# A change to a kernel

A Trainium2 kernel in raw Bass. Each change is traced through the code before it is run; then its result is given, and at the end why.

## The inputs

The reference program's inputs, by name, type and shape:

~~~text
x: float32 [16, 128, 128]
ctx_1024: float32 [16, 128, 128]
L0_attn_Wq: float32 [128, 128]
L0_attn_bq: float32 [128]
L0_attn_Wk: float32 [128, 128]
L0_attn_bk: float32 [128]
L0_attn_Wv: float32 [128, 128]
L0_attn_bv: float32 [128]
L0_attn_Wo: float32 [128, 128]
L0_attn_bo: float32 [128]
L0_xattn_Wq: float32 [128, 128]
L0_xattn_Wk: float32 [128, 128]
L0_xattn_Wv: float32 [128, 128]
L0_xattn_bv: float32 [128]
L0_xattn_Wo: float32 [128, 128]
L0_xattn_bo: float32 [128]
L0_ffn_router_w1: float32 [128, 128]
L0_ffn_router_w2: float32 [128, 16]
L0_ffn_w1: float32 [16, 128, 256]
L0_ffn_w2: float32 [16, 128, 256]
L0_ffn_w3: float32 [16, 256, 128]
~~~

## The kernel

This version passes the check below.

~~~python
import numpy as np
import concourse.bass as bass
from concourse import mybir
from contextlib import ExitStack
B, S, D = 16, 128, 128
H, HD = 16, 8
E, CAP, F = 16, 32, 256
HT = 4
NG = B // HT
MT = F // 128
EPS = 1e-5
MASKED = -1e30
RSQRT_MAGIC = 1597463007
NEWTON = 3
C_ID, C_HM, C_IOTA = 0, 128, 128 + H
C_END = C_IOTA + CAP
WQ, WK, WV, WO, XQ, XK, XV, XO, RW1 = range(9)
BV, BO, XBV, XBO = range(4)
def constants():
    c = np.zeros((128, C_END), np.float32)
    c[:, C_ID:C_ID + 128] = np.eye(128)
    p = np.arange(128)
    c[:, C_HM:C_HM + H] = (p[:, None] // HD == np.arange(H)) * np.float32(HD ** -0.5)
    c[:, C_IOTA:C_IOTA + CAP] = np.arange(CAP)
    own = np.zeros((128, HT), np.float32)
    own[p, (p // HD) % HT] = 1.0
    q, k = p[:, None], p[None, :]
    causal = np.where(k <= q, 0.0, MASKED)
    strict = np.where((k < q) | ((q == 0) & (k == 0)), 0.0, MASKED)
    return np.concatenate([c, own], 1), np.stack([np.eye(128), causal, strict], 1).astype(np.float32)
def decoder_kernel(nc, x, ctx_t, consts, masks, weights, bias_cols, bias_rows, rw2, w1, w2, w3, out):
    f32, bf16, i32 = mybir.dt.float32, mybir.dt.bfloat16, mybir.dt.int32
    ALU, ACT, AX = mybir.AluOpType, mybir.ActivationFunctionType, mybir.AxisListType
    ctx = ExitStack()
    with ctx:
        def sb(name, shape, dt=f32):
            return ctx.enter_context(nc.sbuf_tensor(name, shape, dt))
        def ps(name, shape):
            return ctx.enter_context(nc.psum_tensor(name, shape, f32))
        def sem(name):
            return ctx.enter_context(nc.semaphore(name))
        resid = sb("resid", [128, B, 128])
        kv = sb("kv", [128, 4 * B * 128])
        qt = kv[:, 0:2048].rearrange("p (b q) -> p b q", b=B)
        kt = kv[:, 2048:4096].rearrange("p (b k) -> p b k", b=B)
        vt = kv[:, 4096:6144].rearrange("p (b k) -> p b k", b=B)
        work = sb("work", [128, 8192])
        cst = sb("cst", [128, C_END + HT])
        maskf = sb("maskf", [128, 3, 128])
        ident = cst[:, C_ID:C_ID + 128]
        head_mask = cst[:, C_HM:C_HM + H]
        iota = cst[:, C_IOTA:C_IOTA + CAP]
        own = cst[:, C_END:C_END + HT]
        ident_b = sb("ident_b", [128, 128], bf16)
        mask_b = [sb(f"mask_b{i}", [128, HT, 128], bf16) for i in range(2)]
        wt = sb("wt", [128, 9, 128])
        wo_own = [sb(f"wo_own{i}", [128, HT, 128]) for i in range(2)]
        bcol = sb("bcol", [128, 2])
        brow = sb("brow", [128, 4, 128])
        rw2p = sb("rw2p", [128, 32])
        keys_bd = [work[:, 2048 * r:2048 * r + 2048].rearrange("p (h k) -> p h k", h=H) for r in range(2)]
        queries = [sb(f"queries{r}", [128, 128]) for r in range(2)]
        values = [sb(f"values{r}", [128, 128]) for r in range(2)]
        probs = [work[:, 4096 + 1024 * u:5120 + 1024 * u].rearrange("p (h k) -> p h k", h=8) for u in (0, 1)]
        probs_t = [work[:, 6144 + 512 * i:6656 + 512 * i] for i in range(4)]
        neg_max = [sb(f"neg_max{u}", [128, 8]) for u in range(2)]
        sums = [sb(f"sums{r}", [128, H]) for r in range(2)]
        rec_small = sb("rec_small", [128, H])
        rec = [sb(f"rec{r}", [128, HT, 4, 32]) for r in range(2)]
        rec_t = [sb(f"rec_t{r}", [128, HT, 128]) for r in range(2)]
        heads = [sb(f"heads{r}", [128, HT, 128]) for r in range(2)]
        bn6 = sb("bn6", [128, B, 6])
        mv = sb("mv", [128, B, 2])
        var = sb("var", [128, B])
        rs = sb("rs", [128, B])
        tmp = sb("tmp", [128, B])
        rsi = sb("rsi", [128, B], i32)
        normed4 = sb("normed4", [128, HT, 128])
        normed4_t = sb("normed4_t", [128, HT, 128])
        ctx4 = sb("ctx4", [128, HT, 128])
        hid = sb("hid", [128, HT, 128])
        hid_e = sb("hid_e", [128, HT, 128])
        lneg = sb("lneg", [128, 1])
        zsum = sb("zsum", [128, 1])
        probs_e = sb("probs_e", [128, 128])
        left = sb("left", [128, 128])
        top = sb("top", [128, CAP])
        tsum = sb("tsum", [128, 1])
        picked = sb("picked", [128, 128])
        place = sb("place", [128, 2, 128])
        ones = sb("ones", [128, 128])
        place_t = sb("place_t", [128, 2, 128])
        sel = [sb(f"sel{r}", [128, E, CAP]) for r in range(2)]
        selw = [sb(f"selw{r}", [128, E, CAP]) for r in range(2)]
        scatter = sb("scatter", [128, B, 4, 128])
        exp_in = kv[:, :].rearrange("p (e b c) -> p e b c", e=E, b=B)
        exp_out = work[:, :].rearrange("p (b m d) -> p b m d", b=B, m=4)
        exp_out_g = work[:, :].rearrange("p (g b m d) -> p g b m d", g=NG, b=HT, m=4)
        w1s = [sb(f"w1s{r}", [128, F]) for r in range(2)]
        w2s = [sb(f"w2s{r}", [128, F]) for r in range(2)]
        w3s = [sb(f"w3s{r}", [128, MT, 128]) for r in range(2)]
        gate_s = [sb(f"gate_s{m}", [128, 512]) for m in range(MT)]
        act_s = [sb(f"act_s{r}", [128, MT, 512]) for r in range(2)]
        y_s = [sb(f"y_s{r}", [128, NG, 128]) for r in range(2)]
        score_p = ps("score_p", [128, 4, HT, 128])
        turn_p = [ps(f"turn_p{i}", [128, HT, 128]) for i in range(2)]
        heads_p = ps("heads_p", [128, HT, 128])
        aux_p = ps("aux_p", [128, HT, 128])
        banks = [score_p[:, i] for i in range(4)] + [turn_p[0][:], turn_p[1][:], heads_p[:], aux_p[:]]
        s_x = sem("s_x")
        s_const = sem("s_const")
        s_ctx = sem("s_ctx")
        s_dve_const = sem("s_dve_const")
        s_pool_const = sem("s_pool_const")
        s_n4 = sem("s_n4")
        s_n4t = sem("s_n4t")
        s_n4c = sem("s_n4c")
        s_qp = sem("s_qp")
        s_kp = sem("s_kp")
        s_vp = sem("s_vp")
        s_qk_out = sem("s_qk_out")
        s_v_out = sem("s_v_out")
        s_biased = sem("s_biased")
        s_keys = sem("s_keys")
        s_q = sem("s_q")
        s_v = sem("s_v")
        s_scored = sem("s_scored")
        s_maxed = sem("s_maxed")
        s_exped = sem("s_exped")
        s_rec = sem("s_rec")
        s_rec_turned = sem("s_rec_turned")
        s_rec_copied = sem("s_rec_copied")
        s_turned = sem("s_turned")
        s_turn_copied = sem("s_turn_copied")
        s_mixed = sem("s_mixed")
        s_heads = sem("s_heads")
        s_projected = sem("s_projected")
        s_added = sem("s_added")
        s_r1 = sem("s_r1")
        s_r1e = sem("s_r1e")
        s_r1d = sem("s_r1d")
        s_r1s = sem("s_r1s")
        s_lg = sem("s_lg")
        s_lm = sem("s_lm")
        s_le = sem("s_le")
        s_place = sem("s_place")
        s_pt = sem("s_pt")
        s_pc = sem("s_pc")
        s_sel = sem("s_sel")
        s_selw = sem("s_selw")
        s_gat = sem("s_gat")
        s_gc = sem("s_gc")
        s_st = sem("s_st")
        s_sc = sem("s_sc")
        s_w = [sem(f"s_w{r}") for r in range(2)]
        s_gate = sem("s_gate")
        s_value = sem("s_value")
        s_silu = sem("s_silu")
        s_act = sem("s_act")
        s_y = sem("s_y")
        s_yc = sem("s_yc")
        s_yd = [sem(f"s_yd{r}") for r in range(2)]
        s_comb = sem("s_comb")
        s_fin = sem("s_fin")
        s_out = sem("s_out")
        CONSTS = 16 * 6
        block = ctx.enter_context(nc.Block())
        JOBS = 2 * B
        PREPS = JOBS // HT
        def at_least(n, least):
            return not isinstance(n, int) or n >= least
        def steps(engine, step, slot):
            step(0)
            with engine.Fori(1, 3) as k:
                step(k, SELF)
            step(3)
            step(4)
            with engine.Fori(5, 7) as k:
                step(k, CROSS)
            step(7)
            slot(JOBS, 0, k=PREPS)
            slot(JOBS + 1, 1, k=PREPS)
        SELF, CROSS = 0, 1
        def kind_of(n, kind):
            return kind if not isinstance(n, int) else SELF if n < B else CROSS
        @block.sync
        def _(sp):
            for g in range(NG):
                sp.dma_start(resid[:, HT * g:HT * g + HT, :],
                             x[HT * g:HT * g + HT].rearrange("b s d -> s b d")).then_inc(s_x, 16)
                if g == 0:
                    sp.dma_start(cst[:], consts).then_inc(s_const, 16)
                    sp.dma_start(wt[:], weights).then_inc(s_const, 16)
                    sp.dma_start(maskf[:], masks).then_inc(s_const, 16)
                    sp.dma_start(bcol[:], bias_cols).then_inc(s_const, 16)
                    sp.dma_start(brow[:], bias_rows).then_inc(s_const, 16)
            sp.wait_ge(s_pool_const, 1)
            sp.dma_start(rw2p[:, 0:E], rw2).then_inc(s_const, 16)
            sp.dma_start(ctx4[:], ctx_t[0]).then_inc(s_ctx, 16)
            with sp.Fori(1, NG) as g:
                sp.wait_ge(s_vp, g + NG)
                sp.dma_start(ctx4[:], ctx_t[g]).then_inc(s_ctx, 16)
            def load(e, r):
                sp.dma_start(w1s[r][:], w1[e]).then_inc(s_w[r], 16)
                sp.dma_start(w2s[r][:], w2[e]).then_inc(s_w[r], 16)
                sp.dma_start(w3s[r][:], w3[e].rearrange("(m p) d -> p m d", m=MT)).then_inc(s_w[r], 16)
            def spread(m, e4):
                e = m * 4 + e4
                sp.wait_ge(s_yc, e + 1)
                for b4 in range(HT):
                    dst = exp_out_g[CAP * e4:CAP * e4 + CAP, :, b4, m, :]
                    sp.dma_start(dst, y_s[e4 % 2][CAP * b4:CAP * b4 + CAP, :, :]).then_inc(s_yd[e4 % 2], 16)
            load(0, 0)
            load(1, 1)
            with sp.Fori(0, E // 4 - 1) as m:
                for e4 in range(4):
                    spread(m, e4)
                    load(m * 4 + e4 + 2, e4 % 2)
            for e4 in range(4):
                spread(E // 4 - 1, e4)
                if e4 < 2:
                    load(E - 2 + e4, e4 % 2)
            for g in range(NG):
                sp.wait_ge(s_fin, HT * (g + 1))
                sp.dma_start(out[HT * g:HT * g + HT].rearrange("b s d -> s b d"),
                             resid[:, HT * g:HT * g + HT, :]).then_inc(s_out, 16)
            sp.wait_ge(s_out, 16 * NG)
        @block.tensor
        def _(pe):
            pe.wait_ge(s_const, CONSTS)
            def piece(q, i, kind, bank):
                wq, wk, wv = (WQ, WK, WV) if kind == SELF else (XQ, XK, XV)
                source = normed4_t if kind == SELF else ctx4
                if i == 0:
                    pe.wait_ge(s_n4, q + 1)
                    for b in range(HT):
                        last = nc.tensor.transpose(bank[:, b, :], normed4[:, b, :], ident)
                    last.then_inc(s_n4t, 1)
                elif i == 1:
                    pe.wait_ge(s_n4c, q + 1)
                    nc.tensor.matmul(bank, wt[:, wq, :], normed4_t[:], start=True, stop=True).then_inc(s_qp, 1)
                elif i == 2:
                    if kind == CROSS:
                        pe.wait_ge(s_ctx, q * 16 - 16 * (NG - 1))
                    nc.tensor.matmul(bank, wt[:, wk, :], source[:], start=True, stop=True).then_inc(s_kp, 1)
                else:
                    for b in range(HT):
                        last = nc.tensor.matmul(bank[:, b, :], source[:, b, :], wt[:, wv, :], start=True, stop=True)
                    last.then_inc(s_vp, 1)
            for i in range(4):
                piece(0, i, SELF, banks[i])
            pe.wait_ge(s_dve_const, 1)
            def score(n, r, u, kind):
                if at_least(n, 1):
                    pe.wait_ge(s_exped, n * 2 + u - 1)
                elif u == 0:
                    pe.wait_ge(s_qk_out, 2)
                    pe.wait_ge(s_v_out, 1)
                if u == 0:
                    pe.wait_ge(s_keys, n + 1)
                    pe.wait_ge(s_q, n + 1)
                for i in (2 * u, 2 * u + 1):
                    nc.tensor.matmul(score_p[:, i], ident_b[:], mask_b[kind][:], start=True, stop=False)
                    last = nc.tensor.matmul(score_p[:, i], queries[r][:], keys_bd[r][:, HT * i:HT * i + HT, :],
                                            start=False, stop=True)
                last.then_inc(s_scored, 1)
            def turn(n, g):
                if g % 2 == 0:
                    pe.wait_ge(s_exped, n * 2 + g // 2 + 1)
                if at_least(n, 1) or g >= 2:
                    pe.wait_ge(s_turn_copied, n * 4 + g - 1)
                for j in range(HT):
                    last = nc.tensor.transpose(turn_p[g % 2][:, j, :], probs[g // 2][:, HT * (g % 2) + j, :], ident)
                last.then_inc(s_turned, 1)
            def mix(n, r, g):
                if g == 0:
                    pe.wait_ge(s_v, n + 1)
                    if at_least(n, 1):
                        pe.wait_ge(s_added, n)
                pe.wait_ge(s_turn_copied, n * 4 + g + 1)
                rows = slice(32 * g, 32 * g + 32)
                last = nc.tensor.matmul(heads_p[rows], values[r][:, rows], probs_t[g], start=True, stop=True)
                if g == 3:
                    last.then_inc(s_mixed, 1)
            def turn_rec(n, r, i, q):
                pe.wait_ge(s_rec, n + 1)
                if isinstance(n, int) and n >= HT * (PREPS - 1):
                    pe.wait_ge(s_rec_copied, n)
                    i = None
                if i == 0:
                    pe.wait_ge(s_n4c, q + 1)
                elif i == 3:
                    pe.wait_ge(s_v_out, q + 1)
                elif i is not None:
                    pe.wait_ge(s_qk_out, q * 2 + i)
                for j in range(HT):
                    last = nc.tensor.transpose(aux_p[:, j, :], rec[r][:, j].rearrange("p g w -> p (g w)"), ident)
                last.then_inc(s_rec_turned, 1)
            def project(n, r, kind):
                pe.wait_ge(s_heads, n + 1)
                for j in range(HT):
                    last = nc.tensor.matmul(heads_p[:, 0, :], heads[r][:, j, :], wo_own[kind][:, j, :],
                                            start=(j == 0), stop=(j == HT - 1))
                last.then_inc(s_projected, 1)
            def slot(n, b, kind=None, prep=None, k=None):
                r = b % 2
                has, has1, has2 = not isinstance(n, int) or n < JOBS, at_least(n, 1) and (not isinstance(n, int) or n <= JOBS), at_least(n, 2)
                if has:
                    score(n, r, 0, kind_of(n, kind))
                if has2:
                    project(n - 2, r, kind_of(n - 2 if isinstance(n, int) else n, kind))
                if has1:
                    turn(n - 1, 0)
                    turn(n - 1, 1)
                    mix(n - 1, 1 - r, 0)
                if has:
                    score(n, r, 1, kind_of(n, kind))
                if has1:
                    turn_rec(n - 1, 1 - r, (b - 1) % HT, k if b == 0 else k + 1)
                    mix(n - 1, 1 - r, 1)
                    turn(n - 1, 2)
                    turn(n - 1, 3)
                    mix(n - 1, 1 - r, 2)
                if prep is not None:
                    if has1:
                        pe.wait_ge(s_rec_copied, n)
                    piece(prep[0], b, prep[1], aux_p[:])
                if has1:
                    mix(n - 1, 1 - r, 3)
            def step(k, kind=None):
                for b in range(HT):
                    n = k * HT + b
                    prep = None if isinstance(k, int) and k == PREPS - 1 else (k + 1, kind_of((k + 1) * HT if isinstance(k, int) else k, kind))
                    slot(n, b, kind, prep, k)
            steps(pe, step, slot)
            pe.wait_ge(s_added, JOBS)
            with pe.Fori(0, NG) as g:
                pe.wait_ge(s_n4, g + PREPS + 1)
                for b in range(HT):
                    last = nc.tensor.transpose(banks[0][:, b, :], normed4[:, b, :], ident)
                last.then_inc(s_n4t, 1)
                pe.wait_ge(s_n4c, g + PREPS + 1)
                nc.tensor.matmul(banks[1], wt[:, RW1, :], normed4_t[:], start=True, stop=True).then_inc(s_r1, 1)
                pe.wait_ge(s_r1s, g + 1)
                for b in range(HT):
                    last = nc.tensor.matmul(banks[2][32 * b:32 * b + 32, 0, :], rw2p[:], hid[:, b, :], start=True, stop=True)
                last.then_inc(s_lg, 1)
                pe.wait_ge(s_place, g + 1)
                for i in range(2):
                    last = nc.tensor.transpose(banks[3][:, i, :], place[:, i, :], ident)
                last.then_inc(s_pt, 1)
                for b in range(HT):
                    pe.wait_ge(s_sel, g * HT + b + 1)
                    if b < 2:
                        pe.wait_ge(s_gc, g * HT)
                        pe.wait_ge(s_sc, g * HT)
                    else:
                        pe.wait_ge(s_gc, g * HT + b - 1)
                        pe.wait_ge(s_sc, g * HT + b - 1)
                    nc.tensor.matmul(banks[4 + b % 2], normed4[:, b, :], sel[b % 2][:], start=True, stop=True).then_inc(s_gat, 1)
                    pe.wait_ge(s_selw, g * HT + b + 1)
                    for m in range(4):
                        last = nc.tensor.transpose(banks[6 + b % 2][:, m, :], selw[b % 2][:, 4 * m:4 * m + 4, :], ident)
                    last.then_inc(s_st, 1)
            def gate_value(e, e4):
                r = e4 % 2
                pe.wait_ge(s_w[r], (e - e4) * 24 + 48 * (e4 // 2 + 1))
                for m in range(MT):
                    if not (isinstance(e, int) and e == 0):
                        pe.wait_ge(s_act, e * MT + m - 1)
                    cols = slice(128 * m, 128 * m + 128)
                    nc.tensor.matmul(banks[m], w1s[r][:, cols], exp_in[:, e], start=True, stop=True).then_inc(s_gate, 1)
                    nc.tensor.matmul(banks[2 + m], w2s[r][:, cols], exp_in[:, e], start=True, stop=True).then_inc(s_value, 1)
            def outputs(e, e4):
                r = e4 % 2
                pe.wait_ge(s_act, e * MT + MT)
                if not (isinstance(e, int) and e < 2):
                    pe.wait_ge(s_yc, e - 1)
                for g in range(NG):
                    for m in range(MT):
                        last = nc.tensor.matmul(banks[4 + r][:, g, :], act_s[r][:, m, 128 * g:128 * g + 128],
                                                w3s[r][:, m, :], start=(m == 0), stop=(m == MT - 1))
                last.then_inc(s_y, 1)
            pe.wait_ge(s_gc, B)
            gate_value(0, 0)
            for e4 in range(3):
                gate_value(e4 + 1, e4 + 1)
                outputs(e4, e4)
            with pe.Fori(1, E // 4) as m4:
                for e4 in range(4):
                    gate_value(m4 * 4 + e4, e4)
                    outputs(m4 * 4 + e4 - 1, (e4 + 3) % 4)
            outputs(E - 1, 3)
            for r in range(2):
                pe.wait_ge(s_yd[r], 16 * HT * E // 2)
            pe.wait_ge(s_sc, B)
            pe.wait_ge(s_act, E * MT)
            for b in range(B):
                if b >= 4:
                    pe.wait_ge(s_fin, b - 3)
                for m in range(4):
                    last = nc.tensor.matmul(banks[b % 4][:, 0, :], scatter[:, b, m, :], exp_out[:, b, m, :],
                                            start=(m == 0), stop=(m == 3))
                last.then_inc(s_comb, 1)
        @block.scalar
        def _(act):
            act.wait_ge(s_const, CONSTS)
            def piece(q, i, kind, bank):
                group = (q if kind == SELF else q - NG) * HT
                if i == 0:
                    act.wait_ge(s_n4t, q + 1)
                    if at_least(q, 1):
                        act.wait_ge(s_qp, q)
                        act.wait_ge(s_vp, q)
                    nc.scalar.copy(normed4_t[:], bank).then_inc(s_n4c, 1)
                elif i in (1, 2):
                    act.wait_ge((s_qp, s_kp)[i - 1], q + 1)
                    out = (qt, kt)[i - 1][:, bass.ds(group, HT), :]
                    if kind == SELF:
                        last = nc.scalar.activation(out, bank, ACT.Identity, bias=bcol[:, i - 1:i])
                    else:
                        last = nc.scalar.copy(out, bank)
                    last.then_inc(s_qk_out, 1)
            for i in range(3):
                piece(0, i, SELF, banks[i])
            def exps(n, r, u):
                act.wait_ge(s_maxed, n * 2 + u + 1)
                if at_least(n, 1):
                    act.wait_ge(s_turned, n * 4 + 2 * u - 2)
                if at_least(n, 2) and u == 0:
                    act.wait_ge(s_rec, n - 1)
                for h in range(8):
                    last = nc.scalar.activation(probs[u][:, h, :], score_p[:, 2 * u + h // HT, h % HT, :], ACT.Exp,
                                                bias=neg_max[u][:, h:h + 1], accum_out=sums[r][:, 8 * u + h:8 * u + h + 1])
                last.then_inc(s_exped, 1)
            def slot(n, b, kind=None, prep=None, k=None):
                if not isinstance(n, int) or n < JOBS:
                    exps(n, b % 2, 0)
                if at_least(n, 1) and (not isinstance(n, int) or n <= JOBS):
                    act.wait_ge(s_rec_turned, n)
                    if at_least(n, 3):
                        act.wait_ge(s_heads, n - 2)
                    nc.scalar.copy(rec_t[1 - b % 2][:], aux_p[:]).then_inc(s_rec_copied, 1)
                if not isinstance(n, int) or n < JOBS:
                    if prep is not None and b < 3:
                        piece(prep[0], b, prep[1], aux_p[:])
                    exps(n, b % 2, 1)
            def step(k, kind=None):
                for b in range(HT):
                    prep = None if isinstance(k, int) and k == PREPS - 1 else (k + 1, kind_of((k + 1) * HT if isinstance(k, int) else k, kind))
                    slot(k * HT + b, b, kind, prep, k)
            steps(act, step, slot)
            with act.Fori(0, NG) as g:
                act.wait_ge(s_n4t, g + PREPS + 1)
                nc.scalar.copy(normed4_t[:], banks[0]).then_inc(s_n4c, 1)
                act.wait_ge(s_r1, g + 1)
                nc.scalar.activation(hid_e[:], banks[1], ACT.Exp, scale=-1.0).then_inc(s_r1e, 1)
                act.wait_ge(s_lm, g + 1)
                nc.scalar.activation(probs_e[:], banks[2][:, 0, :], ACT.Exp, bias=lneg[:], accum_out=zsum[:]).then_inc(s_le, 1)
                act.wait_ge(s_pt, g + 1)
                nc.scalar.copy(place_t[:], banks[3][:, 0:2, :]).then_inc(s_pc, 1)
                for b in range(HT):
                    act.wait_ge(s_gat, g * HT + b + 1)
                    nc.scalar.copy(exp_in[:, :, g * HT + b, :],
                                   banks[4 + b % 2].rearrange("p a b -> p (a b)").rearrange("p (e c) -> p e c", e=E)
                                   ).then_inc(s_gc, 1)
            def silu(e):
                for m in range(MT):
                    act.wait_ge(s_gate, e * MT + m + 1)
                    if not (isinstance(e, int) and e == 0):
                        act.wait_ge(s_act, e * MT + m - 1)
                    nc.scalar.activation(gate_s[m][:], banks[m], ACT.Silu).then_inc(s_silu, 1)
            def copy_out(e, e4):
                act.wait_ge(s_y, e + 1)
                if not (isinstance(e, int) and e < 2):
                    act.wait_ge(s_yd[e4 % 2], (e - e4) * 8 * HT + 16 * HT * (e4 // 2))
                nc.scalar.copy(y_s[e4 % 2][:], banks[4 + e4 % 2]).then_inc(s_yc, 1)
            silu(0)
            for e4 in range(3):
                silu(e4 + 1)
                copy_out(e4, e4)
            with act.Fori(1, E // 4) as m4:
                for e4 in range(4):
                    silu(m4 * 4 + e4)
                    if e4 == 0:
                        act.wait_ge(s_y, m4 * 4)
                        act.wait_ge(s_yd[1], m4 * 32 * HT - 16 * HT)
                        nc.scalar.copy(y_s[1][:], banks[5]).then_inc(s_yc, 1)
                    else:
                        copy_out(m4 * 4 + e4 - 1, e4 - 1)
            copy_out(E - 1, 3)
        @block.gpsimd
        def _(pool):
            nc.gpsimd.memset(rw2p[:], 0.0).then_inc(s_pool_const, 1)
            nc.gpsimd.memset(ones[:], 1.0).then_inc(s_pool_const, 1)
            def add_bias(q, kind):
                pool.wait_ge(s_n4, q + 1)
                group = resid[:, bass.ds((q if kind == SELF else q - NG) * HT, HT), :]
                row = brow[:, BO if kind == SELF else XBO, :].unsqueeze(1).broadcast_to([128, HT, 128])
                nc.gpsimd.tensor_tensor(group, group, row, ALU.add).then_inc(s_biased, 1)
            def fetch(n, r, kind, q=None):
                batch = n if kind == SELF else n - B
                if q is not None:
                    pool.wait_ge(s_qk_out, q * 2 + 2)
                if at_least(n, 2):
                    pool.wait_ge(s_scored, n * 2 - 2)
                nc.gpsimd.tensor_tensor(keys_bd[r], kt[:, batch, :].unsqueeze(1).broadcast_to([128, H, 128]),
                                        head_mask.unsqueeze(2).broadcast_to([128, H, 128]), ALU.mult
                                        ).then_inc(s_keys, 1)
                nc.gpsimd.tensor_copy(queries[r][:], qt[:, batch, :]).then_inc(s_q, 1)
            def fetch_values(n, r, kind, q=None):
                if q is not None:
                    pool.wait_ge(s_v_out, q + 1)
                if at_least(n, 2):
                    pool.wait_ge(s_mixed, n - 1)
                nc.gpsimd.tensor_copy(values[r][:], vt[:, n if kind == SELF else n - B, :]).then_inc(s_v, 1)
            pool.wait_ge(s_const, CONSTS)
            fetch(0, 0, SELF, 0)
            add_bias(0, SELF)
            def step(k, kind=None):
                last_step = isinstance(k, int) and k == PREPS - 1
                for b in range(HT):
                    n = k * HT + b
                    fetch_values(n, b % 2, kind_of(n, kind), k if b == 0 else None)
                    if not (last_step and b == 3):
                        fetch(n + 1, (b + 1) % 2, kind_of(n + 1 if isinstance(n, int) else n, kind), k + 1 if b == 3 else None)
                    if b == 1 and not last_step:
                        add_bias(k + 1, kind_of((k + 1) * HT if isinstance(k, int) else k, kind))
            def no_slot(n, b, k):
                pass
            steps(pool, step, no_slot)
            with pool.Fori(0, NG) as g:
                for b in range(HT):
                    pool.wait_ge(s_sel, g * HT + b + 1)
                    if b >= 2:
                        pool.wait_ge(s_st, g * HT + b - 1)
                    else:
                        pool.wait_ge(s_st, g * HT)
                    nc.gpsimd.tensor_tensor(selw[b % 2][:], sel[b % 2][:],
                                            place_t[:, 1, 32 * b:32 * b + E].unsqueeze(2).broadcast_to([128, E, CAP]),
                                            ALU.mult).then_inc(s_selw, 1)
        @block.vector
        def _(dve):
            def stats(first, col):
                for i in range(HT):
                    nc.vector.bn_stats(bn6[:, col + i, :], resid[:, first + i, :])
                dve.drain()
                for i in range(HT):
                    nc.vector.bn_aggr(mv[:, col + i, :], bn6[:, col + i, :])
            def rsqrt(cols):
                v, y, w, i = var[:, cols], rs[:, cols], tmp[:, cols], rsi[:, cols]
                dve.drain()
                nc.vector.tensor_scalar(v, mv[:, cols, 1], EPS, None, ALU.add)
                dve.drain()
                nc.vector.tensor_scalar(i, v.bitcast(i32), 1, None, ALU.logical_shift_right)
                dve.drain()
                nc.vector.tensor_scalar(y.bitcast(i32), i, -1.0, float(RSQRT_MAGIC), ALU.mult, ALU.add)
                for _ in range(NEWTON):
                    dve.drain()
                    nc.vector.tensor_tensor(w, y, y, ALU.mult)
                    dve.drain()
                    nc.vector.scalar_tensor_tensor(w, w, -0.5, v, ALU.mult, ALU.mult)
                    dve.drain()
                    nc.vector.scalar_tensor_tensor(y, w, 1.5, y, ALU.add, ALU.mult)
                dve.drain()
            def normalise(first, col, count):
                if not (isinstance(count, int) and count == 0):
                    dve.wait_ge(s_n4t, count)
                for b in range(HT):
                    last = nc.vector.tensor_scalar(normed4[:, b, :], resid[:, first + b, :], mv[:, bass.ds(col + b, 1), 0],
                                                   rs[:, bass.ds(col + b, 1)], ALU.subtract, ALU.mult)
                last.then_inc(s_n4, 1)
            dve.wait_ge(s_const, CONSTS)
            nc.vector.tensor_copy(ident_b[:], maskf[:, 0, :])
            for i in range(2):
                nc.vector.tensor_copy(mask_b[i][:], maskf[:, 1 + i, :].unsqueeze(1).broadcast_to([128, HT, 128]))
            for i, w in enumerate((WO, XO)):
                last = nc.vector.tensor_tensor(wo_own[i][:], wt[:, w, :].unsqueeze(1).broadcast_to([128, HT, 128]),
                                               own.unsqueeze(2).broadcast_to([128, HT, 128]), ALU.mult)
            last.then_inc(s_dve_const, 1)
            for g in range(NG):
                dve.wait_ge(s_x, g * 16 + 16)
                stats(g * HT, g * HT)
            rsqrt(slice(0, B))
            normalise(0, 0, 0)
            def values_out(q, kind, bank):
                dve.wait_ge(s_vp, q + 1)
                group = (q if kind == SELF else q - NG) * HT
                row = brow[:, BV if kind == SELF else XBV, :].unsqueeze(1).broadcast_to([128, HT, 128])
                return nc.vector.tensor_tensor(vt[:, bass.ds(group, HT), :], bank, row, ALU.add).then_inc(s_v_out, 1)
            values_out(0, SELF, banks[3])
            def maximum(n, u):
                dve.wait_ge(s_scored, n * 2 + u + 1)
                nc.vector.tensor_reduce(neg_max[u][:], score_p[:, 2 * u:2 * u + 2].rearrange("p a h k -> p (a h) k"),
                                        AX.X, ALU.max, negate=True).then_inc(s_maxed, 1)
            def copy_turned(n, g):
                dve.wait_ge(s_turned, n * 4 + g + 1)
                nc.vector.tensor_copy(probs_t[g], turn_p[g % 2][:].rearrange("p a b -> p (a b)")).then_inc(s_turn_copied, 1)
            def slot(n, b, kind=None, prep=None, k=None):
                r = b % 2
                has, has1, has2 = not isinstance(n, int) or n < JOBS, at_least(n, 1) and (not isinstance(n, int) or n <= JOBS), at_least(n, 2)
                if has:
                    maximum(n, 0)
                if prep is not None and b == 0:
                    q, to = prep
                    if to == CROSS:
                        dve.drain()
                        stats((q - NG) * HT, 0)
                        rsqrt(slice(0, HT))
                        normalise((q - NG) * HT, 0, q)
                    else:
                        normalise(q * HT, q * HT, q)
                if has2:
                    dve.wait_ge(s_projected, n - 1)
                    batch = n - 2 if kind_of(n - 2 if isinstance(n, int) else n, kind) == SELF else n - 2 - B
                    if b == 2:
                        dve.wait_ge(s_biased, k + 1)
                    nc.vector.tensor_tensor(resid[:, batch, :], heads_p[:, 0, :], resid[:, batch, :], ALU.add).then_inc(s_added, 1)
                if has1:
                    copy_turned(n - 1, 0)
                    copy_turned(n - 1, 1)
                if has:
                    maximum(n, 1)
                if has1:
                    dve.wait_ge(s_exped, n * 2)
                    if at_least(n, 3):
                        dve.wait_ge(s_rec_turned, n - 2)
                    nc.vector.reciprocal(rec_small[:], sums[1 - r][:])
                    dve.drain()
                    nc.vector.tensor_copy(rec[1 - r][:], rec_small[:].rearrange("p (g j) -> p j g", j=HT).unsqueeze(3)
                                          .broadcast_to([128, HT, 4, 32])).then_inc(s_rec, 1)
                    copy_turned(n - 1, 2)
                    copy_turned(n - 1, 3)
                if prep is not None and b == 3:
                    values_out(prep[0], prep[1], aux_p[:])
                if has1:
                    dve.wait_ge(s_mixed, n)
                    dve.wait_ge(s_rec_copied, n)
                    nc.vector.tensor_tensor(heads[1 - r][:], heads_p[:], rec_t[1 - r][:], ALU.mult).then_inc(s_heads, 1)
            def step(k, kind=None):
                for b in range(HT):
                    prep = None if isinstance(k, int) and k == PREPS - 1 else (k + 1, kind_of((k + 1) * HT if isinstance(k, int) else k, kind))
                    slot(k * HT + b, b, kind, prep, k)
            steps(dve, step, slot)
            dve.wait_ge(s_added, JOBS)
            dve.wait_ge(s_pool_const, 2)
            with dve.Fori(0, NG) as g:
                dve.wait_ge(s_gat, g * HT)
                stats(g * HT, 0)
                rsqrt(slice(0, HT))
                normalise(g * HT, 0, g + PREPS)
                dve.wait_ge(s_r1e, g + 1)
                nc.vector.tensor_scalar(hid_e[:], hid_e[:], 1.0, None, ALU.add).then_inc(s_r1d, 1)
                dve.wait_ge(s_r1d, g * 2 + 1)
                nc.vector.reciprocal(hid_e[:], hid_e[:]).then_inc(s_r1d, 1)
                dve.wait_ge(s_r1d, g * 2 + 2)
                nc.vector.tensor_tensor(hid[:], hid_e[:], banks[1], ALU.mult).then_inc(s_r1s, 1)
                dve.wait_ge(s_lg, g + 1)
                nc.vector.tensor_reduce(lneg[:], banks[2][:, 0, :], AX.X, ALU.max, negate=True).then_inc(s_lm, 1)
                dve.wait_ge(s_le, g + 1)
                nc.vector.tensor_copy(left[:], probs_e[:])
                for i in range(CAP // 8):
                    dve.drain()
                    nc.vector.max(top[:, 8 * i:8 * i + 8], left[:])
                    dve.drain()
                    nc.vector.match_replace(left[:], top[:, 8 * i:8 * i + 8], left[:], -1.0)
                dve.drain()
                nc.vector.tensor_scalar(picked[:], left[:], 0.0, None, ALU.is_lt)
                nc.vector.reduce_sum(tsum[:], top[:], AX.X)
                dve.drain()
                nc.vector.tensor_tensor_scan(left[:], ones[:], picked[:], 0.0, ALU.mult, ALU.add)
                nc.vector.scalar_tensor_tensor(tsum[:], zsum[:], 1e-9, tsum[:], ALU.mult, ALU.add)
                dve.drain()
                nc.vector.tensor_tensor(place[:, 0, :], left[:], picked[:], ALU.mult)
                nc.vector.reciprocal(tsum[:], tsum[:])
                dve.drain()
                nc.vector.tensor_scalar(place[:, 0, :], place[:, 0, :], -1.0, None, ALU.add)
                nc.vector.scalar_tensor_tensor(place[:, 1, :], probs_e[:], tsum[:, 0:1], picked[:], ALU.mult, ALU.mult).then_inc(s_place, 1)
                dve.wait_ge(s_pc, g + 1)
                def select(b):
                    if b >= 2:
                        dve.wait_ge(s_selw, g * HT + b - 1)
                        dve.wait_ge(s_gat, g * HT + b - 1)
                    else:
                        dve.wait_ge(s_selw, g * HT)
                        dve.wait_ge(s_gat, g * HT)
                    nc.vector.tensor_tensor(sel[b % 2][:], place_t[:, 0, 32 * b:32 * b + E].unsqueeze(2).broadcast_to([128, E, CAP]),
                                            iota.unsqueeze(1).broadcast_to([128, E, CAP]), ALU.is_equal).then_inc(s_sel, 1)
                def copy_scatter(b):
                    dve.wait_ge(s_st, g * HT + b + 1)
                    nc.vector.tensor_copy(scatter[:, g * HT + b, :, :], banks[6 + b % 2]).then_inc(s_sc, 1)
                select(0)
                select(1)
                copy_scatter(0)
                select(2)
                copy_scatter(1)
                select(3)
                copy_scatter(2)
                copy_scatter(3)
            def activate(e, r):
                for m in range(MT):
                    dve.wait_ge(s_silu, e * MT + m + 1)
                    dve.wait_ge(s_value, e * MT + m + 1)
                    if not (isinstance(e, int) and e < 2):
                        dve.wait_ge(s_y, e - 1)
                    nc.vector.tensor_tensor(act_s[r][:, m, :], gate_s[m][:], banks[2 + m].rearrange("p a b -> p (a b)"),
                                            ALU.mult).then_inc(s_act, 1)
            activate(0, 0)
            activate(1, 1)
            with dve.Fori(1, E // 2) as e2:
                for r in range(2):
                    activate(e2 * 2 + r, r)
            for b in range(B):
                dve.wait_ge(s_comb, b + 1)
                nc.vector.tensor_tensor(resid[:, b, :], banks[b % 4][:, 0, :], resid[:, b, :], ALU.add).then_inc(s_fin, 1)
def kernel(x, ctx_1024, L0_attn_Wq, L0_attn_bq, L0_attn_Wk, L0_attn_bk, L0_attn_Wv, L0_attn_bv, L0_attn_Wo, L0_attn_bo,
           L0_xattn_Wq, L0_xattn_Wk, L0_xattn_Wv, L0_xattn_bv, L0_xattn_Wo, L0_xattn_bo,
           L0_ffn_router_w1, L0_ffn_router_w2, L0_ffn_w1, L0_ffn_w2, L0_ffn_w3):
    import concourse.bacc as bacc
    from concourse.bass_utils import run_bass_kernel_spmd
    consts, masks = constants()
    square = [L0_attn_Wq, L0_attn_Wk, L0_attn_Wv, L0_attn_Wo, L0_xattn_Wq, L0_xattn_Wk, L0_xattn_Wv, L0_xattn_Wo]
    weights = np.stack([np.asarray(w).T for w in square] + [np.asarray(L0_ffn_router_w1)], 1)
    rows = np.stack([np.asarray(r) for r in (L0_attn_bv, L0_attn_bo, L0_xattn_bv, L0_xattn_bo)])
    arrays = {
        "x": np.asarray(x),
        "ctx_t": np.asarray(ctx_1024).reshape(NG, HT * S, D).transpose(0, 2, 1),
        "consts": consts,
        "masks": masks,
        "weights": weights,
        "bias_cols": np.stack([np.asarray(L0_attn_bq), np.asarray(L0_attn_bk)], 1),
        "bias_rows": np.broadcast_to(rows, (128, 4, 128)),
        "rw2": np.asarray(L0_ffn_router_w2),
        "w1": np.asarray(L0_ffn_w1),
        "w2": np.asarray(L0_ffn_w2),
        "w3": np.asarray(L0_ffn_w3),
    }
    arrays = {k: np.ascontiguousarray(v) for k, v in arrays.items()}
    nc = bacc.Bacc("TRN2", target_bir_lowering=False, num_devices=1)
    aps = {k: nc.dram_tensor(k, v.shape, mybir.dt.from_np(v.dtype), kind="ExternalInput").ap() for k, v in arrays.items()}
    out = nc.dram_tensor("out", (B, S, D), mybir.dt.float32, kind="ExternalOutput").ap()
    decoder_kernel(nc, **aps, out=out)
    return run_bass_kernel_spmd(nc, [arrays], core_ids=[0]).results[0]["out"]
~~~

## The check

Each version is built for the chip and then run in the instruction-level simulator with its race detector on. The run must end, and the outputs must be finite and agree with the reference within bounds. A version can fail by a data race, a semaphore race, a deadlock, NaN or inf, wrong values, a read of memory that it has not written, or a refusal by the build. The simulator fills memory that was never written with NaN and refuses most reads of bytes that still belong to an earlier tile.

## Change 1, to the kernel above

~~~diff
--- before.py
+++ after.py
@@ -181,6 +181,7 @@
             slot(JOBS, 0, k=PREPS)
             slot(JOBS + 1, 1, k=PREPS)
         SELF, CROSS = 0, 1
+        PIECES = {SELF: (0, 1, 2, 3), CROSS: (2, 0, 1, 3)}
         def kind_of(n, kind):
             return kind if not isinstance(n, int) else SELF if n < B else CROSS
         @block.sync
@@ -282,7 +283,7 @@
                 last = nc.tensor.matmul(heads_p[rows], values[r][:, rows], probs_t[g], start=True, stop=True)
                 if g == 3:
                     last.then_inc(s_mixed, 1)
-            def turn_rec(n, r, i, q):
+            def turn_rec(n, r, i, q, nth=None):
                 pe.wait_ge(s_rec, n + 1)
                 if isinstance(n, int) and n >= HT * (PREPS - 1):
                     pe.wait_ge(s_rec_copied, n)
@@ -292,7 +293,7 @@
                 elif i == 3:
                     pe.wait_ge(s_v_out, q + 1)
                 elif i is not None:
-                    pe.wait_ge(s_qk_out, q * 2 + i)
+                    pe.wait_ge(s_qk_out, q * 2 + nth)
                 for j in range(HT):
                     last = nc.tensor.transpose(aux_p[:, j, :], rec[r][:, j].rearrange("p g w -> p (g w)"), ident)
                 last.then_inc(s_rec_turned, 1)
@@ -313,18 +314,22 @@
                     turn(n - 1, 0)
                     turn(n - 1, 1)
                     mix(n - 1, 1 - r, 0)
+                    if b == 0 or prep is None:
+                        turn_rec(n - 1, 1 - r, 3, k)
+                    else:
+                        done = PIECES[prep[1]][:b]
+                        turn_rec(n - 1, 1 - r, done[-1], k + 1, sum(i in (1, 2) for i in done))
+                    mix(n - 1, 1 - r, 1)
                 if has:
                     score(n, r, 1, kind_of(n, kind))
                 if has1:
-                    turn_rec(n - 1, 1 - r, (b - 1) % HT, k if b == 0 else k + 1)
-                    mix(n - 1, 1 - r, 1)
                     turn(n - 1, 2)
                     turn(n - 1, 3)
                     mix(n - 1, 1 - r, 2)
                 if prep is not None:
                     if has1:
                         pe.wait_ge(s_rec_copied, n)
-                    piece(prep[0], b, prep[1], aux_p[:])
+                    piece(prep[0], PIECES[prep[1]][b], prep[1], aux_p[:])
                 if has1:
                     mix(n - 1, 1 - r, 3)
             def step(k, kind=None):
@@ -442,9 +447,9 @@
                         act.wait_ge(s_heads, n - 2)
                     nc.scalar.copy(rec_t[1 - b % 2][:], aux_p[:]).then_inc(s_rec_copied, 1)
                 if not isinstance(n, int) or n < JOBS:
+                    exps(n, b % 2, 1)
                     if prep is not None and b < 3:
-                        piece(prep[0], b, prep[1], aux_p[:])
-                    exps(n, b % 2, 1)
+                        piece(prep[0], PIECES[prep[1]][b], prep[1], aux_p[:])
             def step(k, kind=None):
                 for b in range(HT):
                     prep = None if isinstance(k, int) and k == PREPS - 1 else (k + 1, kind_of((k + 1) * HT if isinstance(k, int) else k, kind))
@@ -524,7 +529,7 @@
                     fetch_values(n, b % 2, kind_of(n, kind), k if b == 0 else None)
                     if not (last_step and b == 3):
                         fetch(n + 1, (b + 1) % 2, kind_of(n + 1 if isinstance(n, int) else n, kind), k + 1 if b == 3 else None)
-                    if b == 1 and not last_step:
+                    if b == 2 and not last_step:
                         add_bias(k + 1, kind_of((k + 1) * HT if isinstance(k, int) else k, kind))
             def no_slot(n, b, k):
                 pass
@@ -601,6 +606,34 @@
                 has, has1, has2 = not isinstance(n, int) or n < JOBS, at_least(n, 1) and (not isinstance(n, int) or n <= JOBS), at_least(n, 2)
                 if has:
                     maximum(n, 0)
+                if has1:
+                    dve.wait_ge(s_exped, n * 2)
+                    nc.vector.reciprocal(rec_small[:], sums[1 - r][:])
+                    dve.drain()
+                    if at_least(n, 3):
+                        dve.wait_ge(s_rec_turned, n - 2)
+                    nc.vector.tensor_copy(rec[1 - r][:], rec_small[:].rearrange("p (g j) -> p j g", j=HT).unsqueeze(3)
+                                          .broadcast_to([128, HT, 4, 32])).then_inc(s_rec, 1)
+                if has2:
+                    batch = n - 2 if kind_of(n - 2 if isinstance(n, int) else n, kind) == SELF else n - 2 - B
+                    if b == 2:
+                        dve.wait_ge(s_biased, k + 1)
+                    dve.wait_ge(s_projected, n - 1)
+                    nc.vector.tensor_tensor(resid[:, batch, :], heads_p[:, 0, :], resid[:, batch, :], ALU.add).then_inc(s_added, 1)
+                if has1:
+                    copy_turned(n - 1, 0)
+                    copy_turned(n - 1, 1)
+                if has:
+                    maximum(n, 1)
+                if has1:
+                    copy_turned(n - 1, 2)
+                    copy_turned(n - 1, 3)
+                if prep is not None and b == 3:
+                    values_out(prep[0], prep[1], aux_p[:])
+                if has1:
+                    dve.wait_ge(s_rec_copied, n)
+                    dve.wait_ge(s_mixed, n)
+                    nc.vector.tensor_tensor(heads[1 - r][:], heads_p[:], rec_t[1 - r][:], ALU.mult).then_inc(s_heads, 1)
                 if prep is not None and b == 0:
                     q, to = prep
                     if to == CROSS:
@@ -610,33 +643,6 @@
                         normalise((q - NG) * HT, 0, q)
                     else:
                         normalise(q * HT, q * HT, q)
-                if has2:
-                    dve.wait_ge(s_projected, n - 1)
-                    batch = n - 2 if kind_of(n - 2 if isinstance(n, int) else n, kind) == SELF else n - 2 - B
-                    if b == 2:
-                        dve.wait_ge(s_biased, k + 1)
-                    nc.vector.tensor_tensor(resid[:, batch, :], heads_p[:, 0, :], resid[:, batch, :], ALU.add).then_inc(s_added, 1)
-                if has1:
-                    copy_turned(n - 1, 0)
-                    copy_turned(n - 1, 1)
-                if has:
-                    maximum(n, 1)
-                if has1:
-                    dve.wait_ge(s_exped, n * 2)
-                    if at_least(n, 3):
-                        dve.wait_ge(s_rec_turned, n - 2)
-                    nc.vector.reciprocal(rec_small[:], sums[1 - r][:])
-                    dve.drain()
-                    nc.vector.tensor_copy(rec[1 - r][:], rec_small[:].rearrange("p (g j) -> p j g", j=HT).unsqueeze(3)
-                                          .broadcast_to([128, HT, 4, 32])).then_inc(s_rec, 1)
-                    copy_turned(n - 1, 2)
-                    copy_turned(n - 1, 3)
-                if prep is not None and b == 3:
-                    values_out(prep[0], prep[1], aux_p[:])
-                if has1:
-                    dve.wait_ge(s_mixed, n)
-                    dve.wait_ge(s_rec_copied, n)
-                    nc.vector.tensor_tensor(heads[1 - r][:], heads_p[:], rec_t[1 - r][:], ALU.mult).then_inc(s_heads, 1)
             def step(k, kind=None):
                 for b in range(HT):
                     prep = None if isinstance(k, int) and k == PREPS - 1 else (k + 1, kind_of((k + 1) * HT if isinstance(k, int) else k, kind))
~~~

### Trace

1. Hunks in order.
- `PIECES` is added: SELF (0,1,2,3), CROSS (2,0,1,3).
- PE `turn_rec` takes `nth`; its wait on `s_qk_out` becomes `q * 2 + nth`.
- PE `slot`: `turn_rec` and `mix(n-1, 1-r, 1)` move before `score(n, r, 1)`. The prep piece is indexed through `PIECES` (`aux_p`, `normed4_t`, `ctx4`).
- ACT `slot`: the prep piece moves after `exps(n, ., 1)` and uses `PIECES` (`qt`, `kt`, `normed4_t`, `s_qk_out`, `s_n4c`).
- Pool: `add_bias` moves from b == 1 to b == 2 (`resid`, `s_biased`).
- DVE `slot`: the reciprocal and `rec` copy move up behind `maximum(n, 0)`; the `stats`/`rsqrt`/`normalise` prep moves to the very end, behind the `heads` product (`normed4`, `s_n4`, `s_mixed`, `s_heads`).

2. Does each `turn_rec` still wait for the consumer of the piece last put in `aux_p`? SELF, k=1, q=2: b=1 has done=(0), `s_n4c` ≥ 3; b=2 has done=(0,1), nth=1, `s_qk_out` ≥ 5, the fifth increment being q=2's first; b=3 has nth=2, value 6. CROSS, k=3, q=4: b=1 has done=(2), nth=1, value 9; b=2 has done=(2,0), `s_n4c` ≥ 5; b=3 has nth=2, value 10. At b=0 the call is `turn_rec(.., 3, k)`, so `s_v_out` ≥ k+1, which is the values piece of q=k. In step 7, job 27 at b=0 waits `s_v_out` ≥ 8; jobs 28 to 31 take `s_rec_copied` ≥ n. All match.

3. Does the CROSS order break `ctx4` or `normed4_t`? For q=5 the keys piece waits `s_ctx` ≥ 32. That DMA is issued after `s_vp` ≥ 5, posted by q=4's values piece in the previous slot, so this is a stall without a cycle. ACT writes `normed4_t` only after `s_qp` ≥ q and `s_vp` ≥ q, which cover its last readers. Pool waits `s_qk_out` ≥ 2q+2, both outputs, in either order. Closed.

4. Does the moved ACT piece block anything in step 0? Slot 0: PE does score(0,0), score(0,1), then piece(1,0), which waits `s_n4` ≥ 2. DVE does maximum(0,0), maximum(0,1), then `normalise` for q=1, because `has1` is false at n=0 and neither `s_mixed` nor `s_rec_copied` is awaited. `s_n4` reaches 2. ACT does exps(0,0), exps(0,1), then copies `normed4_t`, making `s_n4c` 2. No stall.

5. Slot 1 under the new order. PE: score(1,0) needs `s_exped` ≥ 1; turns (0,0) and (0,1); mix(0,0); `turn_rec(0)` needs `s_rec` ≥ 1 and `s_n4c` ≥ 2. DVE: maximum(1,0), waits `s_exped` ≥ 2, reciprocal, `dve.drain()`, `rec` copy, `s_rec` = 1. ACT: exps(1,0), then `s_rec_turned` ≥ 1, then copies `rec_t`. PE then runs mix(0,1), score(1,1), turns 2 and 3, mix(0,2), piece 1 (waits `s_rec_copied` ≥ 1 and `s_n4c` ≥ 2), and mix(0,3), giving `s_mixed` = 1. DVE waits for exactly that and writes `heads`. Slots 2 and 3 go the same way: pieces 2 and 3 read `normed4_t`, and no piece there waits on DVE's tail.

6. Data hazards of the earlier `rec` write: `rec[1-r]` is reused after `s_rec_turned` ≥ n-2, the turn of job n-3, its last reader. `sums` is rewritten by ACT only after `s_rec` ≥ n-1. `heads_p` is written by mix(n-1, 0) only after `s_added` ≥ n-1, still posted by DVE in slot n after its projected add. `add_bias(k+1)` still waits `s_n4` ≥ k+2, so it follows the read of the un-biased rows; at b=2 DVE waits `s_biased` ≥ k+1, which step k-1 posts. These close.

7. The moved `normalise`, at the first slot having both `has1` and a prep at b=0: k=1 (first trip of `Fori(1, 3)`), n=4, prep (2, SELF). Who must post `s_n4` = 3? The count so far is 1 from the prologue and 2 from slot 0. Only `normalise` for q=2 supplies the third, and it now sits behind
`dve.wait_ge(s_rec_copied, n)` and `dve.wait_ge(s_mixed, n)` with n=4, plus the `heads` product.

8. Who posts `s_mixed` = 4? Jobs 0 to 2 posted 3 in slots 1 to 3. The fourth is `if g == 3: last.then_inc(s_mixed, 1)` in mix(3, ., 3), the last call of PE's slot 4. In front of it on the same engine stands `piece(prep[0], PIECES[prep[1]][b], prep[1], aux_p[:])`, here piece(2, 0, SELF), opening with `pe.wait_ge(s_n4, q + 1)`, value 3.

9. The cycle: PE waits for `s_n4` ≥ 3 before it issues mix(3,3); DVE waits for `s_mixed` ≥ 4 before it issues `normalise` for q=2. Can another instruction supply either? `s_n4` is incremented only in `normalise`, `s_mixed` only in `mix`. The Trainium skill page on PSUM says the VectorE queue is strict FIFO; the TensorE page lets only weight loads be pulled ahead, with matmuls in program order, and PE is stopped at a semaphore wait anyway. Nothing breaks the cycle. The old DVE order ran `normalise` right after `maximum(n, 0)`, before the `s_mixed` wait.

10. Do both engines actually arrive there? PE in slot 4: score(4,0) needs `s_exped` ≥ 7 and `s_keys` ≥ 5. Pool's fetch of job 4 needs `s_qk_out` ≥ 4, posted by ACT's slot 2 piece. `turn_rec(3)` needs `s_v_out` ≥ 2, posted by DVE in slot 3. PE reaches the piece wait; DVE reaches the `s_mixed` wait. The stall is certain on every schedule.

11. For CROSS, piece 2 is first at b=0 and waits only on `s_ctx`, and piece 0 comes at b=1, after DVE's slot has ended. That order suits the late `normalise`, but the SELF order was left with piece 0 at b=0, and it is met first.

12. Weighing: no race was found in slots 0 to 3, and the cross-engine cycle at n=4 is certain. The forecast is that the run stops in the first trip of the first loop with PE and DVE waiting on each other.

Verdict before the run: it deadlocks (chance of passing: 2 in 100).

### Result

The version deadlocked.

~~~text
DeadlockException: Deadlock detected!
simulate(): machine quiescent with 14 timeline(s) still parked — deadlock:
  Core 0: PE waits for DVE, DVE waits for PE.
  The program has branches, so an instruction said to be still to come may never run.
  Core 0: PE is stuck at I-573 (Matmult, kernel.py:238): s_n4 (Sem105) is 2 and must be >= 3. DVE I-3952 (TensorScalarPtr, kernel.py:575) would add 1, but comes 13 instructions after I-3891, where DVE is stuck; 4 more instructions would add to it.
  Core 0: DVE is stuck at I-3891 (TensorTensor, kernel.py:636): s_mixed (Sem125) is 3 and must be >= 4. PE I-580 (Matmult, kernel.py:283) would add 1, but comes 5 instructions after I-573, where PE is stuck; 20 more instructions would add to it.
  Core 0: PL is stuck at I-5154 (FusedRegOps, just before kernel.py:521): s_mixed (Sem125) is 3 and must be >= 4. PE I-580 (Matmult, kernel.py:283) would add 1, but comes 5 instructions after I-573, where PE is stuck; 20 more instructions would add to it.
  Core 0: SP is st
~~~

## Trying a fix

Steps 7 to 9 found this fault. PE's line 238 is `piece(2, 0, SELF)` waiting for `s_n4` 3; DVE's line 636 is the `heads` product waiting for `s_mixed` 4. Pool waits downstream; SP's line is cut. The prep must precede the `s_mixed` wait.

~~~diff
--- before.py
+++ after.py
@@ -631,8 +631,4 @@
                 if prep is not None and b == 3:
                     values_out(prep[0], prep[1], aux_p[:])
-                if has1:
-                    dve.wait_ge(s_rec_copied, n)
-                    dve.wait_ge(s_mixed, n)
-                    nc.vector.tensor_tensor(heads[1 - r][:], heads_p[:], rec_t[1 - r][:], ALU.mult).then_inc(s_heads, 1)
                 if prep is not None and b == 0:
                     q, to = prep
@@ -644,4 +640,8 @@
                     else:
                         normalise(q * HT, q * HT, q)
+                if has1:
+                    dve.wait_ge(s_rec_copied, n)
+                    dve.wait_ge(s_mixed, n)
+                    nc.vector.tensor_tensor(heads[1 - r][:], heads_p[:], rec_t[1 - r][:], ALU.mult).then_inc(s_heads, 1)
             def step(k, kind=None):
                 for b in range(HT):
~~~

In slot 4 DVE now reaches `normalise` after `copy_turned(3, 3)`, whose turn PE issues before the piece. `s_n4` becomes 3, PE goes on to mix(3,3), and `s_mixed` becomes 4. The prep stays late and the piece orders stay. The remaining risk is a fault in later slots that the stall hid, chiefly in the CROSS order; the counts of `s_qk_out`, `s_ctx` and `s_biased` close on recounting. Chance of passing: 90 in 100.

The patched version passed the check.

The run confirms that the patch cures the cycle and that no other fault of the check shows; the patched version was not run on a chip. "The prep must precede the `s_mixed` wait" holds for SELF only: CROSS has piece 0 at b=1. The patch moves both, so it orders the CROSS prep more than needed and gives up its place behind the `heads` product.

## Why change 1 failed

An engine that runs in program order cannot post an increment that stands behind a wait whose own increment depends on it. Before the change `normalise` stood right after `maximum(n, 0)`, ahead of that wait.

A chip would hang too: by the Trainium skill's PSUM page VectorE's queue is strict FIFO, by its TensorE page only LDWEIGHTS is pulled ahead, and every remaining post stands behind a stuck wait.

The trace in hindsight. The forecast was right, and steps 7 to 9 decided it. Recounted: `s_qk_out` 5, 6, 9 and 10, `s_ctx` 32, `s_exped` 7 and `s_v_out` 2 all agree with the code. The first run settles step 10, that both engines arrive, and step 4, that slot 0 does not stall. The patched version passes with the lines of steps 2, 3 and 6 unchanged, which supports them. It runs the CROSS piece order, but not step 11's reading that a CROSS `normalise` may stay last: the patch moved that too.

To carry over. When a producer is moved later in one engine's slot, past a wait, find where the other engine consumes it and check that the increment for that wait is not issued after that point, on that engine or on one that waits for it in turn. Check the first trip where the guards around the wait are true, and each piece order separately.
